# Expert loop software-pipelined one stage deeper: doubled activation buffers and PSUM banks, shared-expert units moved to one bank, and a new hand-over to the shared tail

A Trainium2 kernel in raw Bass, reviewed for correctness before it was run.

## The reference

~~~python
import numpy as np
import jax
import jax.numpy as jnp
def _softmax(x, axis=-1):
    return jax.nn.softmax(x, axis=axis)
def _gelu(x):
    return jax.nn.gelu(x, approximate=True)
def _silu(x):
    return jax.nn.silu(x)
def _sigmoid(x):
    return jax.nn.sigmoid(x)
def _layernorm(x, axis=-1, eps=1e-05):
    m = jnp.mean(x, axis=axis, keepdims=True)
    v = jnp.var(x, axis=axis, keepdims=True)
    return (x - m) / jnp.sqrt(v + eps)
def _scatter_add(tgt, idx, src, axis=0):
    return tgt.at[idx].add(src)
def _segment_sum(src, seg, n):
    return jax.ops.segment_sum(src, seg, n)
kernel_name = 'mk_xattn_ffn_d1_seqx_r8_1b0d84'
def setup_inputs(seed: int=0):
    np.random.seed(seed)
    _w = jnp.asarray
    def _rec_inputs():
        import jax
        import jax.numpy as jnp
        _rk = jax.random.key(seed)
        x = -0.0005207 + 1.001 * jax.random.normal(jax.random.fold_in(_rk, 1), (64, 64, 256), jnp.float32)
        _lenS = 64 - jax.random.randint(jax.random.fold_in(_rk, 7), (64,), 0, max(1, 64 // 4) + 1, jnp.int32)
        _lenS2 = 64 - jax.random.randint(jax.random.fold_in(_rk, 8), (64,), 0, max(1, 64 // 4) + 1, jnp.int32)
        _ctx_2048P = jax.random.normal(jax.random.fold_in(_rk, 12), (64, 16, 256), jnp.float32)
        _ctx_2048c = jax.random.dirichlet(jax.random.fold_in(_rk, 512), 0.3 * jnp.ones((16,), jnp.float32), (64, 64))
        _ctx_2048t = jnp.einsum('bsk,bkd->bsd', _ctx_2048c, _ctx_2048P)
        _ctx_2048t = _ctx_2048t * jax.lax.rsqrt(jnp.mean(jnp.square(_ctx_2048t)) + 1e-12) * 0.953939
        ctx_2048 = -5.72187e-05 + 0.999849 * (_ctx_2048t + 0.3 * jax.random.normal(jax.random.fold_in(_rk, 612), (64, 64, 256), jnp.float32))
        _validS = jnp.arange(64)[None, :] < _lenS[:, None]
        _validS2 = jnp.arange(64)[None, :] < _lenS2[:, None]
        _causal = jnp.tril(jnp.ones((64, 64), dtype=bool))
        mask_BxSx4224_bf0 = jnp.logical_not(jnp.ones((64, 64, 528), dtype=bool))
        return (x, ctx_2048, mask_BxSx4224_bf0)
    x, ctx_2048, mask_BxSx4224_bf0 = _rec_inputs()
    def _L0_xattn_setup():
        import jax, jax.numpy as jnp
        import numpy as np
        import math
        DIM = 256
        B, Q_LEN, KV_LEN = (8, 128, 512)
        key = jax.random.key(seed)
        ks = jax.random.split(key, 8)
        x = jax.random.normal(ks[0], (B, Q_LEN, DIM), dtype=jnp.float32)
        mask = jnp.zeros((B, Q_LEN, KV_LEN + Q_LEN), dtype=bool)
        k_cache = jax.random.normal(ks[1], (B, KV_LEN, DIM), dtype=jnp.float32)
        v_cache = jax.random.normal(ks[2], (B, KV_LEN, DIM), dtype=jnp.float32)
        scale = 1.0 / math.sqrt(DIM)
        wq = jax.random.normal(ks[3], (DIM, DIM), dtype=jnp.float32) * scale
        wk = jax.random.normal(ks[4], (DIM, DIM), dtype=jnp.float32) * scale
        wv = jax.random.normal(ks[5], (DIM, DIM), dtype=jnp.float32) * scale
        wo = jax.random.normal(ks[6], (DIM, DIM), dtype=jnp.float32) * scale
        return {'x': x, 'mask': mask, 'k_cache': k_cache, 'v_cache': v_cache, 'wq': wq, 'wk': wk, 'wv': wv, 'wo': wo}
    _L0_xattn_all = _L0_xattn_setup()
    _L0_xattn_in = {k: v for k, v in _L0_xattn_all.items() if k in ('wq', 'wk', 'wv', 'wo')}
    del _L0_xattn_all
    def _L0_ffn_setup():
        import jax, jax.numpy as jnp
        import numpy as np
        B, S, H = (1, 128, 256)
        E, F, FS = (32, 96, 512)
        TOP_K = 4
        SCALE = 0.02
        key = jax.random.key(seed)
        ks = jax.random.split(key, 9)
        return {'hidden_states': jax.random.normal(ks[0], (B, S, H), jnp.float32), 'router_weight': jax.random.normal(ks[1], (E, H), jnp.float32) * SCALE, 'w_gate': jax.random.normal(ks[2], (E, H, F), jnp.float32) * SCALE, 'w_up': jax.random.normal(ks[3], (E, H, F), jnp.float32) * SCALE, 'w_down': jax.random.normal(ks[4], (E, F, H), jnp.float32) * SCALE, 'sw_gate': jax.random.normal(ks[5], (H, FS), jnp.float32) * SCALE, 'sw_up': jax.random.normal(ks[6], (H, FS), jnp.float32) * SCALE, 'sw_down': jax.random.normal(ks[7], (FS, H), jnp.float32) * SCALE, 'sgate_w': jax.random.normal(ks[8], (H, 1), jnp.float32) * SCALE}
    _L0_ffn_all = _L0_ffn_setup()
    _L0_ffn_in = {k: v for k, v in _L0_ffn_all.items() if k in ('router_weight', 'w_gate', 'w_up', 'w_down', 'sw_gate', 'sw_up', 'sw_down', 'sgate_w')}
    del _L0_ffn_all
    return {'x': x, 'ctx_2048': ctx_2048, 'mask_BxSx4224_bf0': mask_BxSx4224_bf0, 'L0_xattn_wq': _L0_xattn_in['wq'], 'L0_xattn_wk': _L0_xattn_in['wk'], 'L0_xattn_wv': _L0_xattn_in['wv'], 'L0_xattn_wo': _L0_xattn_in['wo'], 'L0_ffn_router_weight': _L0_ffn_in['router_weight'], 'L0_ffn_w_gate': _L0_ffn_in['w_gate'], 'L0_ffn_w_up': _L0_ffn_in['w_up'], 'L0_ffn_w_down': _L0_ffn_in['w_down'], 'L0_ffn_sw_gate': _L0_ffn_in['sw_gate'], 'L0_ffn_sw_up': _L0_ffn_in['sw_up'], 'L0_ffn_sw_down': _L0_ffn_in['sw_down'], 'L0_ffn_sgate_w': _L0_ffn_in['sgate_w']}
def reference(x, ctx_2048, mask_BxSx4224_bf0, L0_xattn_wq, L0_xattn_wk, L0_xattn_wv, L0_xattn_wo, L0_ffn_router_weight, L0_ffn_w_gate, L0_ffn_w_up, L0_ffn_w_down, L0_ffn_sw_gate, L0_ffn_sw_up, L0_ffn_sw_down, L0_ffn_sgate_w):
    import jax
    import jax.numpy as jnp
    def _L0_xattn_ref(x, mask, k_cache, v_cache, wq, wk, wv, wo):
        import jax, jax.numpy as jnp
        import numpy as np
        import math
        DIM = 256
        B, Q_LEN, KV_LEN = (8, 128, 512)
        q = jnp.einsum('bsd,ed->bse', x, wq)
        k_new = jnp.einsum('bsd,ed->bse', x, wk)
        v_new = jnp.einsum('bsd,ed->bse', x, wv)
        k = jnp.concatenate([k_cache, k_new], axis=1)
        v = jnp.concatenate([v_cache, v_new], axis=1)
        scale = 1.0 / math.sqrt(q.shape[-1])
        scores = jnp.einsum('bqd,bkd->bqk', q, k) * scale
        attn = jax.nn.softmax(scores, axis=-1)
        out = jnp.einsum('bqk,bkd->bqd', attn, v)
        return jnp.einsum('bqd,ed->bqe', out, wo)
    def _L0_ffn_ref(hidden_states, router_weight, w_gate, w_up, w_down, sw_gate, sw_up, sw_down, sgate_w):
        import jax, jax.numpy as jnp
        import numpy as np
        B, S, H = (1, 128, 256)
        E, F, FS = (32, 96, 512)
        TOP_K = 4
        SCALE = 0.02
        b, s, h = hidden_states.shape
        x = hidden_states.reshape(-1, h)
        T = x.shape[0]
        logits = x @ router_weight.T
        probs = jax.nn.softmax(logits.astype(jnp.float32), axis=-1)
        topv, topi = jax.lax.top_k(probs, TOP_K)
        topv = topv / jnp.sum(topv, axis=-1, keepdims=True)
        topv = topv.astype(probs.dtype)
        combine = jnp.zeros((T, E), probs.dtype).at[jnp.arange(T)[:, None], topi].add(topv)
        g = jnp.einsum('th,ehf->etf', x, w_gate)
        u = jnp.einsum('th,ehf->etf', x, w_up)
        act = jax.nn.silu(g) * u
        out = jnp.einsum('te,etf,efh->th', combine, act, w_down)
        shared = jax.nn.silu(x @ sw_gate) * (x @ sw_up) @ sw_down
        out = out + jax.nn.sigmoid(x @ sgate_w) * shared
        return out.reshape(b, s, h)
    x = x + _L0_xattn_ref(_layernorm(x, axis=-1), mask_BxSx4224_bf0, ctx_2048, ctx_2048, L0_xattn_wq, L0_xattn_wk, L0_xattn_wv, L0_xattn_wo)
    x = x + _L0_ffn_ref(_layernorm(x, axis=-1), L0_ffn_router_weight, L0_ffn_w_gate, L0_ffn_w_up, L0_ffn_w_down, L0_ffn_sw_gate, L0_ffn_sw_up, L0_ffn_sw_down, L0_ffn_sgate_w)
    return x
_drawn_inputs = setup_inputs
def setup_inputs(seed=0):
    import zlib
    import numpy as np
    out = dict(_drawn_inputs(seed))
    spreads = {}
    factors = {'L0_ffn_router_weight': 8.0,
     'L0_ffn_w_gate': 8.0,
     'L0_ffn_w_up': 8.0,
     'L0_ffn_w_down': 8.0,
     'L0_ffn_sw_gate': 4.911,
     'L0_ffn_sw_up': 4.829,
     'L0_ffn_sw_down': 4.861,
     'L0_ffn_sgate_w': 8.0}
    for name, (base, spread) in spreads.items():
        noise = np.random.default_rng([zlib.crc32(name.encode()), seed]).standard_normal(out[name].shape)
        drawn = base * np.exp(spread * noise) if base else spread * noise
        out[name] = jnp.asarray(drawn.astype(out[name].dtype))
    for name, factor in factors.items():
        out[name] = (out[name] * factor).astype(out[name].dtype)
    return out
~~~

## The kernel before

This version passed the check below.

Parts that the change does not touch are left out, as marked.

~~~python
from contextlib import ExitStack
import numpy as np
import concourse.bass as bass
from concourse import mybir
ALU = mybir.AluOpType
ACT = mybir.ActivationFunctionType
AXIS = mybir.AxisListType
F32 = mybir.dt.float32
F32R = mybir.dt.float32r
BF16 = mybir.dt.bfloat16
F16 = mybir.dt.float16
I32 = mybir.dt.int32
U32 = mybir.dt.uint32
P = 128
D = 256
DC = D // P
SEQ = 64
EXPERTS = 32
TOP = 4
F = 96
FS = 512
EPS = 1e-5
SCALE = 1.0 / 16.0
ROW = D + 2 * TOP
RING = 6
BLOCK_SCATTERS = 2 * TOP
def build_xattn_moe(nc, x, ctx, ctx_t, wq_t, wk_t, wv_t, wo_t, router_t, w_gate_up, w_down,
# ... lines 28 to 34 left out
    GT = 4
    FB = FS // P
    EARLY = 3
    SENT_A_STEP = 7
    DOWNS = 4
    YR = 4
# ... lines 41 to 47 left out
    with ExitStack() as stack:
        def sb(name, shape, dt=F32):
            return stack.enter_context(nc.sbuf_tensor(name, shape, dt))
        def sem(name):
            return stack.enter_context(nc.semaphore(name))
        def under(*parts):
            with ExitStack() as passing:
                return [passing.enter_context(nc.sbuf_tensor(name, [P, words], dt))
# ... lines 56 to 80 left out
        (w_plain,) = under(("w_plain", 4 * 512, F32))
        act_t = sb("act_t", [P, FB, 512])
        w_att = [by_chunk(w_plain, n) for n in range(4)]
        w_hi_all, w_lo_all = under(("w_hi_all", 4 * 512, F32R), ("w_lo_all", 4 * 512, F32R))
        arena2 = sb("arena2", [P, 4096])
        w_hi = [by_chunk(w_hi_all, n) for n in range(4)]
        w_lo = [by_chunk(w_lo_all, n) for n in range(4)]
        gt = [arena2[:, 512 * n:512 * n + 512].rearrange("p (s c q) -> p s c q", s=2, c=DC)
              for n in range(2)]
        down_e = [arena2[:, 1024 + 512 * n:1536 + 512 * n].rearrange("p (s d) -> p s d", s=2)
                  for n in range(DOWNS)]
        gate_e = arena2[:, 3072:3264].rearrange("p (s f) -> p s f", s=2)
        act_e = arena2[:, 3264:3456].rearrange("p (s f) -> p s f", s=2)
        act_et = arena2[0:F, 3456:3712].rearrange("p (s q) -> p s q", s=2)
        tile_owner = arena2[:, 3712:3712 + slot_tiles]
        tile_at = arena2[0:EXPERTS, 1024:1024 + slot_tiles]
        tile_here = arena2[0:EXPERTS, 1024 + slot_tiles:1024 + 2 * slot_tiles]
        tile_from = arena2[0:EXPERTS, 1536:1536 + slot_tiles]
        tile_new = arena2[0:EXPERTS, 1536 + slot_tiles:1536 + 2 * slot_tiles]
        tile_named = arena2[:, 2048:2048 + slot_tiles]
        rows = sb("rows", [P, RING, 2, ROW])
        no_row = rows[:, RING - 1, 0, :]
# ... lines 103 to 126 left out
        before = sb("before", [P, P], F16)
        ones_h = sb("ones_h", [P, P], F16)
        onehot = sb("onehot", [P, 2, TOP, EXPERTS], F16)
        chosen = [sb(f"chosen{n}", [P, 2, EXPERTS], F16) for n in range(2)]
        taken = [sb(f"taken{n}", [P, 2, EXPERTS], F16) for n in range(2)]
        slot_prod = sb("slot_prod", [P, 2, TOP, EXPERTS])
        slot = sb("slot", [P, tiles, TOP], I32)
        upto = sb("upto", [EXPERTS, EXPERTS])
        ones_e = sb("ones_e", [EXPERTS, P])
        region = sb("region", [EXPERTS, 1])
        lane = sb("lane", [EXPERTS, 1])
        lanes_after = sb("lanes_after", [P, 1])
        slot_no = sb("slot_no", [P, slot_tiles])
# ... lines 140 to 152 left out
        psum = [stack.enter_context(nc.psum_tensor(f"bank{i}", [P, 512], F32)) for i in range(8)]
        b_t, b_q, b_k, b_v, b_s, b_p, b_o, b_y = psum
        logit_view = b_p[:, 0:2 * (EXPERTS + 1)].rearrange("p (j e) -> p j e", j=2)
        pos_view = b_q[:, 0:2 * EXPERTS].rearrange("p (j e) -> p j e", j=2)
        count_view = b_p[0:EXPERTS, 400:401]
        ends_view = b_p[0:EXPERTS, 404:405]
        from_view, new_view = b_p[:, 0:slot_tiles], b_p[:, slot_tiles:2 * slot_tiles]
        gt_banks = (b_t, b_p)
        gu_view = b_q[:, 0:4 * F].rearrange("p (s f) -> p s f", s=2)
        gate_banks, up_banks, sum_banks = (b_q, b_s), (b_k, b_v), (b_y, b_o)
        S = {n: sem(n) for n in (
            "consts", "dve_consts", "no_rows", "shared_w", "expert_w", "down_w",
            "x_stats", "x_moments", "x_var", "x_rstd", "xn_ready", "xnt_psum", "xnt_ready", "xnt_lo_ready",
            "w_hi_ready", "w_lo_ready",
            "q_psum", "qt_ready", "k_psum", "kt_ready", "v_psum", "v_ready",
            "scores_psum", "negmax_ready", "probs_ready", "probst_psum", "probst_ready",
            "o_psum", "ot_ready", "ot_lo_ready", "y_psum", "rinv_ready", "attended",
            "h_stats_s", "h_moments_s", "h_var_s", "h_rstd_s", "hn_ready", "hnt_psum", "hnt_ready",
            "logits_psum", "logits_ready", "named_ready", "breath", "top_val_ready", "top_idx_ready",
            "onehot_ready", "chosen_ready", "taken_ready", "pos_psum", "pos_read", "slot_ready",
            "count_psum", "ends_psum", "table_psum", "route_dve", "route_act", "tables_ready",
            "gt_psum", "gt_ready", "gu_psum", "gate_e_ready", "act_e_ready",
            "act_et_psum", "act_et_ready", "down_psum", "down_ready",
            "meant_ready", "meant_no_ready", "back_to_ready", "back_ready",
            "sg_psum", "su_psum", "silu_ready", "shared_act", "shared_psum", "shared_added",
            "pick_step", "out_done")}
        w_in = [sem(f"{w}_in") for w in ("wq", "wk", "wv", "wo", "router")]
        x_in = [sem(f"x_in{u}") for u in range(2)]
        ctx_in = [sem(f"ctx_in{u}") for u in range(2)]
        ctxt_in = [sem(f"ctxt_in{u}") for u in range(2)]
        rows_sent = [sem(f"rows_sent{u}") for u in range(RING)]
# ... lines 184 to 186 left out
        AMID, BEHIND = EARLY, EARLY + 1
        POOL_CONSTS = 17
        IDENT_MADE = 5
        WARMING = 24
        WARMING_ON = 3
        DVE_CONSTS = 2
        MARK = {"diffs": 1, "padded": 5, "from": 14, "gate_den": 18}
# ... lines 194 to 196 left out
        def there(b):
            return 0 <= b < blocks
        def tile_of(t):
            return resid[:, t, :]
        def unit_after(pair):
            k = (pair - 4) // 6
            return k if (pair - 4) % 6 == 0 and 0 <= k < 2 * FB + GT else None
        TURNS = ((0, 1, 0, 3), (1, 1, 0, 3), (1, 1, 0, 2), (1, 1, 1, 0))
        assert len(TURNS) == groups - BEHIND and sum(map(sum, TURNS)) == tiles // 2
        def weighed_by(g, f):
            done = sum(map(sum, TURNS[:max(g - BEHIND, 0)]))
            return done + (sum(TURNS[g - BEHIND][:f + 1]) if g >= BEHIND else 0)
        block = stack.enter_context(nc.Block())
        @block.sync
        def _(sp):
# ... lines 212 to 225 left out
            for n in range(-2, blocks):
# ... lines 227 to 239 left out
                if n == 5:
                    sp.dma_start(ws_d[:, :, :], sw_down).then_inc(S["shared_w"], 16)
                if n >= 0:
                    e = EXPERTS // blocks
                    sp.dma_start(w_gu[:, :, e * n:e * n + e, :], w_gate_up[:, :, e * n:e * n + e, :]) \
                        .then_inc(S["expert_w"], 16)
            sp.wait_ge(S["y_psum"], blocks)
            sp.dma_start(w_dn, w_down).then_inc(S["down_w"], 16)
            sp.wait_ge(S["tables_ready"], 1)
            for u in range(RING):
                sp.wait_ge(rows_sent[u], 16 * BLOCK_SCATTERS * len(range(u, blocks, RING)))
            for pair in range(pairs):
                u = pair % RING
# ... lines 253 to 259 left out
                for s in range(2):
                    sp.dma_start(rows[:, u, s, :], sent[bass.ds(at[s], P), :]) \
                        .then_inc(tile_in[u], 16)
            sp.wait_ge(S["down_psum"], pairs)
            for u in range(DOWNS):
                sp.wait_ge(down_sent[u], 32 * (pairs // DOWNS))
            for i in range(tiles // 2):
                wait(sp, "pick_step", 2 * TOP * (i - YR + 1))
# ... lines 268 to 270 left out
            for t in range(tiles - GT, tiles):
                sp.wait_ge(S["shared_added"], t + 1)
                sp.dma_start(out_v[:, t, :], tile_of(t)).then_inc(S["out_done"], 16)
            sp.wait_ge(S["out_done"], 16 * (groups - 1 + GT))
        @block.gpsimd
        def _(pool):
            c = S["consts"]
            pool.memset(ident[:, :], 0.0).then_inc(c, 1)
            pool.memset(before[:, :], 1.0).then_inc(c, 1)
            pool.memset(upto[:, :], 1.0).then_inc(c, 1)
# ... lines 281 to 306 left out
            def inverse_root(b, mo, mo_sem, var, var_sem, rs, rs_sem):
                wait(pool, mo_sem, b + 1)
                pool.tensor_scalar(var[:, :], mo[:, :, 1], EPS, None, ALU.add).then_inc(S[var_sem], 1)
                wait(pool, var_sem, b + 1)
                pool.tensor_tensor(rs[:, :], var[:, :], neg_half[:, :], ALU.pow) \
# ... lines 312 to 324 left out
            def send():
# ... lines 326 to 332 left out
                pool.indirect_dma_start(
                    out=sent,
                    out_offset=bass.IndirectOffsetOnAxis(ap=slot[:, 2 * b + j, k:k + 1], axis=0),
                    in_=rows[:, u, j, :], in_offset=None).then_inc(rows_sent[u], 16)
            def breathe(times):
                for _ in range(times):
                    wait(pool, "breath", breaths[0] - len(pause) + 1)
# ... lines 340 to 360 left out
            while sent_now[0] < len(sends):
                send()
                breathe(3)
            for pair in range(pairs):
                u = pair % DOWNS
                wait(pool, "back_ready", pair // 2 + 1)
                wait(pool, "down_ready", pair + 1)
                for s in range(2):
                    t = 2 * pair + s
                    pool.indirect_dma_start(
                        out=returned,
                        out_offset=bass.IndirectOffsetOnAxis(ap=back[:, t:t + 1], axis=0),
                        in_=down_e[u][:, s, :], in_offset=None).then_inc(down_sent[u], 16)
                    breathe(3)
        @block.scalar
        def _(act):
            for w, src, there_sem in zip((*w_att, wr[:, :, :]), (wq_t, wk_t, wv_t, wo_t, router_t), w_in):
                act.dma_start(w, src.rearrange("(c p) e -> p c e", p=P)).then_inc(there_sem, 16)
            act.wait_ge(S["dve_consts"], DVE_CONSTS)
            act.activation(first_exp[:, :], first_exp[:, :], ACT.Exp)
            def weight_hi(n):
                act.wait_ge(w_in[n], 16)
                act.copy(w_hi[n], w_att[n]).then_inc(S["w_hi_ready"], 1)
            def shared_silu(g, f):
                wait(act, "shared_psum", g)
                wait(act, "sg_psum", FB * g + f + 1)
                act.activation(act_t[:, f, :], gate_banks[f % 2][:, :], ACT.Silu) \
                    .then_inc(S["silu_ready"], 1)
            weight_hi(0)
            weight_hi(1)
            for n in range(-1, blocks + 2):
                if there(n + 1):
                    wait(act, "v_psum", n + 1)
# ... lines 394 to 419 left out
                if there(n - 1):
                    wait(act, "y_psum", n - 1)
                    wait(act, "o_psum", n)
                    act.copy(ot_hi.rearrange("p c t -> p (c t)"), b_o[:, :]).then_inc(S["ot_ready"], 1)
                if there(n + 1):
                    wait(act, "k_psum", n + 2)
                    act.copy(kt.rearrange("p c t -> p (c t)"), b_k[:, :]).then_inc(S["kt_ready"], 1)
                if there(n - 2):
                    b = n - 2
# ... lines 429 to 431 left out
                if there(n + 1):
# ... lines 433 to 435 left out
                    act.copy(v_sb[b % 2].rearrange("p j d -> p (j d)"), b_v[:, :]) \
                        .then_inc(S["v_ready"], 1)
                if there(n - 2):
                    b = n - 2
# ... lines 440 to 444 left out
            act.activation(gate_den[:, :], logits[:, :, EXPERTS], ACT.Exp, scale=-1.0) \
                .then_inc(S["route_act"], 1)
            for g in range(1, EARLY):
                for f in range(FB):
                    shared_silu(g, f)
            def expert_gt(pair):
                wait(act, "gu_psum", pair - 1)
                wait(act, "gt_psum", pair + 1)
                act.copy(gt[pair % 2].rearrange("p s c q -> p (s c q)"), gt_banks[pair % 2][:, :]) \
                    .then_inc(S["gt_ready"], 1)
            def expert_silu(pair):
                wait(act, "act_e_ready", pair)
                wait(act, "gu_psum", pair + 1)
                act.activation(gate_e, gu_view[:, :, 0:F], ACT.Silu).then_inc(S["gate_e_ready"], 1)
            expert_gt(0)
            expert_gt(1)
            for pair in range(pairs):
                expert_silu(pair)
                if pair + 2 < pairs:
                    expert_gt(pair + 2)
                k = unit_after(pair - 1)
                if k is not None and k < 2 * FB and k % 2 == 0:
                    wait(act, "sg_psum", FB * AMID + k // 2 + 1)
                    act.activation(act_t[:, k // 2, :], b_s[:, :], ACT.Silu).then_inc(S["silu_ready"], 1)
            def store(g):
                act.wait_ge(S["pick_step"], TOP * GT * (g + 1))
                act.wait_ge(S["shared_added"], GT * (g + 1))
                act.dma_start(out_v[:, GT * g:GT * (g + 1), :], resid[:, GT * g:GT * (g + 1), :]) \
                    .then_inc(S["out_done"], 16)
            stored = 0
# ... lines 475 to 485 left out
        def _(pe):
# ... lines 487 to 492 left out
            pe.wait_ge(S["dve_consts"], DVE_CONSTS)
            def three_products(out_view, column, stationary, moving, late_sem=None, count=0):
                terms = [(0, 0), (0, 1), (1, 0)] if column else [(0, 0), (1, 0), (0, 1)]
                for n, (s_part, m_part) in enumerate(terms):
                    if n == 2 and late_sem is not None:
                        wait(pe, late_sem, count)
                    for c in range(DC):
                        last = pe.matmul(out_view, stationary(s_part, c), moving(m_part, c),
                                         start=(n == 0 and c == 0), stop=(n == 2 and c == DC - 1))
                return last
            def shared_products(g, f, bank, first_column, done):
                at = first_column + P * f
                for c in range(DC):
                    last = pe.matmul(bank[:, :], ws_gu[:, c, at:at + P],
                                     hnt[:, c, 512 * g:512 * g + 512],
                                     start=(c == 0), stop=(c == DC - 1))
                last.then_inc(S[done], 1)
            def shared_gate_up(g, f):
                wait(pe, "silu_ready", FB * g + f - 1)
                shared_products(g, f, gate_banks[f % 2], 0, "sg_psum")
                wait(pe, "shared_act", FB * g + f - 1)
                shared_products(g, f, up_banks[f % 2], FS, "su_psum")
            def shared_down(g):
                wait(pe, "shared_added", GT * g)
                for f in range(FB):
                    wait(pe, "shared_act", FB * g + f + 1)
                    for t in range(GT):
                        last = pe.matmul(sum_banks[t // 2][:, 256 * (t % 2):256 * (t % 2) + 256],
                                         act_t[:, f, P * t:P * t + P], ws_d[:, f, :],
                                         start=(f == 0 and t % 2 == 0),
                                         stop=(f == FB - 1 and t % 2 == 1))
                last.then_inc(S["shared_psum"], 1)
            def projection(b, n, bank, name):
                w = (w_hi[n], w_lo[n])
                if b == 0:
# ... lines 528 to 535 left out
            for n in range(-1, blocks + 3):
# ... lines 537 to 561 left out
                if there(n - 1):
# ... lines 563 to 565 left out
                    for j in range(2):
                        for s in range(2):
                            at = 256 * j + P * s
                            last = pe.transpose(b_p[:, at:at + P], probs[:, j, s, :], ident[:, :])
                    last.then_inc(S["probst_psum"], 1)
                wait(pe, "pos_read", min(n - 3, blocks))
                if there(n + 1):
                    projection(n + 1, 0, b_q, "q_psum")
                if n == blocks - 1:
                    pe.wait_ge(S["shared_w"], 16 * (DC + 1))
                if n >= blocks - 1:
                    shared_gate_up(0, n - blocks + 1)
                if there(n - 1):
                    b = n - 1
                    u = b % 2
                    wait(pe, "probst_ready", b + 1)
                    wait(pe, "v_ready", b + 1)
                    pe.wait_ge(ctx_in[u], 16 * (b // 2 + 1))
                    for c in range(DC):
                        for j in range(2):
                            at = 256 * c + P * j
                            for s, values in enumerate((ctx_sb[u], v_sb[u])):
                                last = pe.matmul(b_o[:, at:at + P], values[:, j, P * c:P * c + P],
                                                 probst[:, j, s, :], start=(s == 0), stop=(s == 1))
                    last.then_inc(S["o_psum"], 1)
# ... lines 591 to 613 left out
                if there(n + 1):
                    b = n + 1
                    wait(pe, "v_ready", b)
                    if b == 0:
                        pe.wait_ge(S["w_lo_ready"], 3)
# ... lines 619 to 635 left out
                if there(n - 3):
# ... lines 637 to 639 left out
                    wait(pe, "taken_ready", 2 * b + 1)
                    wait(pe, "qt_ready", min(n + 2, blocks))
                    wait(pe, "silu_ready", n - blocks + 2 if (n - blocks) % 2 else n - blocks + 1)
                    where = b_q[:, 0:2 * EXPERTS]
                    pe.matmul(where, before[:, :], chosen[u][:, :, :].rearrange("p j e -> p (j e)"),
                              start=True, stop=False)
                    pe.matmul(where, ones_h[:, :], taken[u][:, :, :].rearrange("p j e -> p (j e)"),
                              start=False, stop=True).then_inc(S["pos_psum"], 1)
            wait(pe, "taken_ready", 2 * blocks)
            pe.matmul(count_view, taken[blocks % 2][:, 0, :], ones_h[:, 0:1], start=True, stop=True) \
                .then_inc(S["count_psum"], 1)
# ... lines 651 to 664 left out
            pe.wait_ge(S["tables_ready"], 4)
            pe.wait_ge(S["expert_w"], 16 * blocks)
            pe.wait_ge(S["down_w"], 16)
            def expert_transpose(pair, halves=(0, 1)):
# ... lines 669 to 671 left out
                for s in halves:
                    for c in range(DC):
                        at = 256 * s + P * c
                        last = pe.transpose(gt_banks[pair % 2][:, at:at + P],
                                            rows[:, u, s, P * c:P * c + P], ident[:, :])
                if 1 in halves:
                    last.then_inc(S["gt_psum"], 1)
            def experts_of(pair):
                _, values = nc.values_load_multi_w_load_instructions(
                    tile_expert[0:1, 2 * pair:2 * pair + 2], engines=[mybir.EngineType.PE],
                    min_val=0, max_val=EXPERTS - 1,
                    skip_runtime_bounds_check_because="a tile's first row over the rows of a region "
                                                      "is the number of an expert")
                return values
            def expert_up(pair, e):
                wait(pe, "gt_ready", pair + 1)
                wait(pe, "act_e_ready", pair)
                for s in range(2):
                    for c in range(DC):
                        last = pe.matmul(gu_view[:, s, :], gt[pair % 2][:, s, c, :],
                                         w_gu[:, c, bass.ds(e[s], 1), :].rearrange("p e f -> p (e f)"),
                                         start=(c == 0), stop=(c == DC - 1))
                last.then_inc(S["gu_psum"], 1)
            def expert_act_transpose(pair):
                wait(pe, "act_e_ready", pair + 1)
                for s in range(2):
                    last = pe.transpose(b_v[0:F, P * s:P * s + P], act_e[:, s, :], ident[:, :])
                last.then_inc(S["act_et_psum"], 1)
            def expert_down(pair, e):
                wait(pe, "down_ready", pair)
                wait(pe, "act_et_ready", pair + 1)
                for s in range(2):
                    last = pe.matmul(b_k[:, 256 * s:256 * s + 256], act_et[:, s, :],
                                     w_dn[:, bass.ds(e[s], 1), :].rearrange("p e d -> p (e d)"),
                                     start=True, stop=True)
                last.then_inc(S["down_psum"], 1)
            def shared_unit(k):
                g, f, t = AMID, k // 2, k - 2 * FB
                if t >= 0:
                    wait(pe, "shared_act", FB * g + FB)
                    for f in range(FB):
                        last = pe.matmul(sum_banks[t // 2][:, 256 * (t % 2):256 * (t % 2) + 256],
                                         act_t[:, f, P * t:P * t + P], ws_d[:, f, :],
                                         start=(f == 0), stop=(f == FB - 1))
                    if t == GT - 1:
                        last.then_inc(S["shared_psum"], 1)
                elif k % 2 == 0:
                    wait(pe, "shared_psum", g)
                    wait(pe, "silu_ready", FB * g + f)
                    shared_products(g, f, b_s, 0, "sg_psum")
                else:
                    wait(pe, "shared_added", GT * g)
                    wait(pe, "shared_act", FB * g + f)
                    shared_products(g, f, b_o, FS, "su_psum")
            expert_transpose(0)
            expert_transpose(1)
            e = [experts_of(0), experts_of(1)]
            expert_up(0, e[0])
            for pair in range(pairs):
                ahead = pair + 2 < pairs
                if ahead:
                    e.append(experts_of(pair + 2))
                    expert_transpose(pair + 2, halves=(0,))
                if pair > 0:
                    expert_down(pair - 1, e[pair - 1])
                expert_act_transpose(pair)
                if ahead:
                    expert_transpose(pair + 2, halves=(1,))
                if pair + 1 < pairs:
                    expert_up(pair + 1, e[pair + 1])
                if unit_after(pair) is not None:
                    shared_unit(unit_after(pair))
            expert_down(pairs - 1, e[pairs - 1])
            pe.wait_ge(S["down_ready"], pairs)
            for g in range(BEHIND, groups):
                for f in range(FB):
                    shared_gate_up(g, f)
                shared_down(g)
        @block.vector
        def _(dve):
            dve.memset(first_exp[:, :], 0.0).then_inc(S["dve_consts"], 1)
            dve.memset(probs.rearrange("p j s k -> p (j s k)"), 0.0).then_inc(S["dve_consts"], 1)
            def row_stats(b, st, st_sem):
                for j in range(2):
                    last = dve.bn_stats(st[:, j, :], tile_of(2 * b + j))
                last.then_inc(S[st_sem], 1)
            def row_moments(b, st, st_sem, mo, mo_sem):
# ... lines 759 to 766 left out
            def normalize(b, mo, rs, dst, done):
                for j in range(2):
                    last = dve.tensor_scalar(dst[:, j, 0:D], tile_of(2 * b + j), mo[:, j, 0:1],
                                             rs[:, j:j + 1], ALU.subtract, ALU.mult)
                last.then_inc(S[done], 1)
            def shared_mul(g, f):
                wait(dve, "silu_ready", FB * g + f + 1)
                wait(dve, "su_psum", FB * g + f + 1)
                dve.tensor_tensor(act_t[:, f, :], up_banks[f % 2][:, :], act_t[:, f, :], ALU.mult) \
                    .then_inc(S["shared_act"], 1)
            def shared_add(g):
                wait(dve, "shared_psum", g + 1)
                for t in range(GT):
                    tile = tile_of(GT * g + t)
                    dve.scalar_tensor_tensor(
                        tile, sum_banks[t // 2][:, 256 * (t % 2):256 * (t % 2) + 256],
                        shared_gate[:, GT * g + t:GT * g + t + 1], tile, ALU.mult, ALU.add) \
                        .then_inc(S["shared_added"], 1)
            for n in range(-2, blocks + 3):
                if there(n - 1):
                    wait(dve, "probs_ready", n)
                    wait(dve, "attended", n - 1)
                    dve.reciprocal(rinv[:, :], rowsum[:, :]).then_inc(S["rinv_ready"], 1)
                if there(n):
                    wait(dve, "scores_psum", n + 1)
                    scores = b_s[:, :].rearrange("p (j s k) -> p j s k", j=2, s=2)
                    for h in range(2):
                        part = slice(SEQ * h, SEQ * h + SEQ)
# ... lines 795 to 827 left out
                if there(n - 3):
                    b = n - 3
                    wait(dve, "onehot_ready", b + 1)
                    with nc.allow_low_precision(reason="sums of 0 and 1, exact in float16"):
                        dve.tensor_reduce(chosen[b % 2][:, :, :],
                                          onehot[:, :, :, :].rearrange("p t k e -> p t e k"),
                                          AXIS.X, ALU.add).then_inc(S["chosen_ready"], 1)
                if there(n + 2):
                    row_moments(n + 2, stats, "x_stats", moments, "x_moments")
                if there(n - 3):
# ... lines 838 to 840 left out
                    dve.tensor_tensor(taken[b % 2][:, 1, :], taken[b % 2][:, 0, :],
                                      chosen[b % 2][:, 0, :], ALU.add).then_inc(S["taken_ready"], 1)
                if there(n - 1):
                    wait(dve, "ot_ready", n)
# ... lines 845 to 847 left out
                if there(n - 3):
                    b = n - 3
                    wait(dve, "taken_ready", 2 * b + 1)
                    dve.tensor_tensor(taken[(b + 1) % 2][:, 0, :], taken[b % 2][:, 1, :],
                                      chosen[b % 2][:, 1, :], ALU.add).then_inc(S["taken_ready"], 1)
                if there(n + 2):
                    wait(dve, "xnt_psum", n + 2)
# ... lines 855 to 886 left out
                if there(n - 3):
                    b = n - 3
                    wait(dve, "pos_read", b + 1)
                    with nc.allow_low_precision(reason="one whole number and zeros"):
                        dve.tensor_reduce(slot[:, 2 * b:2 * b + 2, :], slot_prod[:, :, :, :], AXIS.X,
                                          ALU.add).then_inc(S["slot_ready"], 1)
                if there(n - 1):
                    row_moments(n - 1, h_stats, "h_stats_s", h_moments, "h_moments_s")
# ... lines 895 to 902 left out
            made = [0]
            def made_by(ins, mark=None):
                ins.then_inc(S["route_dve"], 1)
                made[0] += 1
# ... lines 907 to 956 left out
            dve.scalar_tensor_tensor(tile_owner, new_view, lanes_after[:, :], tile_named,
                                     ALU.is_gt, ALU.mult).then_inc(S["tables_ready"], 1)
            dve.wait_ge(S["route_act"], 2)
            made_by(dve.tensor_reduce(top_sum[:, :], combine[:, :, :], AXIS.X, ALU.add))
            n = made_by(dve.tensor_scalar(gate_den[:, :], gate_den[:, :], 1.0, None, ALU.add))
            after(n)
            n = made_by(dve.reciprocal(shared_gate[:, :], gate_den[:, :]))
            made_by(dve.reciprocal(top_sum[:, :], top_sum[:, :]), "gate_den")
            after(made[0])
            made_by(dve.tensor_tensor(combine[:, :, :], combine[:, :, :],
                                      top_sum[:, :].unsqueeze(2).broadcast_to([P, tiles, TOP]),
                                      ALU.mult))
            shared_add(0)
            for g in range(1, EARLY):
                for f in range(2 if g == 1 else 0, FB):
                    shared_mul(g, f)
                if g + 1 < EARLY:
                    shared_add(g)
            dve.wait_ge(S["tables_ready"], 4)
            def expert_act(pair):
                wait(dve, "gate_e_ready", pair + 1)
                wait(dve, "act_et_psum", pair)
                dve.tensor_tensor(act_e, gu_view[:, :, F:2 * F], gate_e, ALU.mult) \
                    .then_inc(S["act_e_ready"], 1)
            def expert_act_copy(pair):
                wait(dve, "down_psum", pair)
                wait(dve, "act_et_psum", pair + 1)
                dve.tensor_copy(act_et.rearrange("p s q -> p (s q)"), b_v[0:F, 0:2 * P]) \
                    .then_inc(S["act_et_ready"], 1)
            def expert_down_copy(pair):
                u = pair % DOWNS
                if pair >= DOWNS:
                    dve.wait_ge(down_sent[u], 32 * (pair // DOWNS))
                wait(dve, "down_psum", pair + 1)
                dve.tensor_copy(down_e[u].rearrange("p s d -> p (s d)"), b_k[:, :]) \
                    .then_inc(S["down_ready"], 1)
            def back_of(half, step):
# ... lines 994 to 1004 left out
                if step == 1:
                    wait(dve, "meant_ready", half + 1)
                    wait(dve, "back_ready", half)
                    dve.tensor_tensor(meant_no[:, :, :], meant[:, :, :], meta[:, :, TOP:2 * TOP],
                                      ALU.mult).then_inc(S["meant_no_ready"], 1)
                if step == 2:
                    wait(dve, "meant_no_ready", half + 1)
                    dve.tensor_reduce(back_to[:, :], meant_no[:, :, :], AXIS.X, ALU.add) \
                        .then_inc(S["back_to_ready"], 1)
                if step == 3:
                    wait(dve, "back_to_ready", half + 1)
                    dve.tensor_tensor(back[:, first:first + 4], back_to[:, :],
                                      slot_no[:, first:first + 4], ALU.max) \
                        .then_inc(S["back_ready"], 1)
            for pair in range(pairs):
                expert_act(pair)
                if pair % 2 == 0:
                    back_of(pair // 2, 0)
                if pair > 0:
                    expert_down_copy(pair - 1)
                if pair % 2 == 0:
                    back_of(pair // 2, 1)
                expert_act_copy(pair)
                if pair % 2 == 0:
                    back_of(pair // 2, 2)
                    back_of(pair // 2, 3)
                if pair == 2:
                    shared_add(EARLY - 1)
                k = unit_after(pair - 1)
                if k is not None and k < 2 * FB and k % 2 == 1:
                    f = k // 2
                    wait(dve, "silu_ready", FB * AMID + f + 1)
                    wait(dve, "su_psum", FB * AMID + f + 1)
                    dve.tensor_tensor(act_t[:, f, :], b_o[:, :], act_t[:, f, :], ALU.mult) \
                        .then_inc(S["shared_act"], 1)
                if k == 2 * FB + GT - 1:
                    shared_add(AMID)
            expert_down_copy(pairs - 1)
            def weigh(i, g):
                wait(dve, "shared_added", GT * g)
                dve.wait_ge(picked_in[i % YR], 16 * (i // YR + 1))
                for k in range(TOP):
                    for j in range(2):
                        t = 2 * i + j
                        tile = tile_of(t)
                        if k > 0:
                            wait(dve, "pick_step", 2 * TOP * i + 2 * (k - 1) + j + 1)
                        dve.scalar_tensor_tensor(tile, picked[i % YR][:, j, k, :],
                                                 combine[:, t, k:k + 1], tile, ALU.mult, ALU.add) \
                            .then_inc(S["pick_step"], 1)
            weighed = 0
# ... lines 1056 to 1063 left out
_OUT = ((64, 64, 256), "float32")
def kernel(x, ctx_2048, mask_BxSx4224_bf0, L0_xattn_wq, L0_xattn_wk, L0_xattn_wv, L0_xattn_wo,
# ... lines 1066 to 1093 left out
    args = {name: nc.dram_tensor(name, a.shape, mybir.dt.from_np(a.dtype), kind="ExternalInput").ap()
            for name, a in arrays.items()}
    tokens = xs.shape[0]
    sent = nc.dram_tensor("sent", (EXPERTS * tokens, ROW), F32, kind="Internal").ap()
    returned = nc.dram_tensor("returned", (2 * tokens * TOP + EXPERTS * P, width), F32, kind="Internal").ap()
    out = nc.dram_tensor("out", (tokens, width), F32, kind="ExternalOutput").ap()
# ... lines 1100 to 1103 left out
~~~

## The change

The change lets TensorE run the up product of pair p+1, the activation transpose of pair p-1 and the down product of pair p-2 in trip p, so it no longer waits on the chain through ScalarE and VectorE. `gu_views`, `act_e`, `act_et` and `act_et_banks` become two deep, with the second `act_et` laid over the retired `slot_prod`. The mid group's shared-expert work keeps only `b_s`, with its own semaphore `unit_psum` and one addition per tile. The first shared products of group `BEHIND` are slipped between the last expert down products, and the pool's pauses after each return scatter are dropped.

~~~diff
--- before.py
+++ after.py
@@ -88,11 +88,10 @@
         gt = [arena2[:, 512 * n:512 * n + 512].rearrange("p (s c q) -> p s c q", s=2, c=DC)
               for n in range(2)]
         down_e = [arena2[:, 1024 + 512 * n:1536 + 512 * n].rearrange("p (s d) -> p s d", s=2)
                   for n in range(DOWNS)]
-        gate_e = arena2[:, 3072:3264].rearrange("p (s f) -> p s f", s=2)
-        act_e = arena2[:, 3264:3456].rearrange("p (s f) -> p s f", s=2)
-        act_et = arena2[0:F, 3456:3712].rearrange("p (s q) -> p s q", s=2)
+        act_e = [arena2[:, 3072 + 192 * n:3264 + 192 * n].rearrange("p (s f) -> p s f", s=2)
+                 for n in range(2)]
         tile_owner = arena2[:, 3712:3712 + slot_tiles]
         tile_at = arena2[0:EXPERTS, 1024:1024 + slot_tiles]
         tile_here = arena2[0:EXPERTS, 1024 + slot_tiles:1024 + 2 * slot_tiles]
         tile_from = arena2[0:EXPERTS, 1536:1536 + slot_tiles]
@@ -129,8 +128,10 @@
         onehot = sb("onehot", [P, 2, TOP, EXPERTS], F16)
         chosen = [sb(f"chosen{n}", [P, 2, EXPERTS], F16) for n in range(2)]
         taken = [sb(f"taken{n}", [P, 2, EXPERTS], F16) for n in range(2)]
         slot_prod = sb("slot_prod", [P, 2, TOP, EXPERTS])
+        act_et = [arena2[0:F, 3456:3712].rearrange("p (s q) -> p s q", s=2),
+                  slot_prod[0:F, :, :, :].rearrange("p j k e -> p (j k e)").rearrange("p (s q) -> p s q", s=2)]
         slot = sb("slot", [P, tiles, TOP], I32)
         upto = sb("upto", [EXPERTS, EXPERTS])
         ones_e = sb("ones_e", [EXPERTS, P])
         region = sb("region", [EXPERTS, 1])
@@ -157,10 +158,11 @@
         count_view = b_p[0:EXPERTS, 400:401]
         ends_view = b_p[0:EXPERTS, 404:405]
         from_view, new_view = b_p[:, 0:slot_tiles], b_p[:, slot_tiles:2 * slot_tiles]
         gt_banks = (b_t, b_p)
-        gu_view = b_q[:, 0:4 * F].rearrange("p (s f) -> p s f", s=2)
-        gate_banks, up_banks, sum_banks = (b_q, b_s), (b_k, b_v), (b_y, b_o)
+        gu_views = [bank[:, 0:4 * F].rearrange("p (s f) -> p s f", s=2) for bank in (b_q, b_o)]
+        act_et_banks = (b_v, b_y)
+        gate_banks, up_banks, sum_banks = (b_q, b_s), (b_v, b_k), (b_y, b_o)
         S = {n: sem(n) for n in (
             "consts", "dve_consts", "no_rows", "shared_w", "expert_w", "down_w",
             "x_stats", "x_moments", "x_var", "x_rstd", "xn_ready", "xnt_psum", "xnt_ready", "xnt_lo_ready",
             "w_hi_ready", "w_lo_ready",
@@ -173,9 +175,9 @@
             "count_psum", "ends_psum", "table_psum", "route_dve", "route_act", "tables_ready",
             "gt_psum", "gt_ready", "gu_psum", "gate_e_ready", "act_e_ready",
             "act_et_psum", "act_et_ready", "down_psum", "down_ready",
             "meant_ready", "meant_no_ready", "back_to_ready", "back_ready",
-            "sg_psum", "su_psum", "silu_ready", "shared_act", "shared_psum", "shared_added",
+            "sg_psum", "su_psum", "silu_ready", "shared_act", "shared_psum", "unit_psum", "shared_added",
             "pick_step", "out_done")}
         w_in = [sem(f"{w}_in") for w in ("wq", "wk", "wv", "wo", "router")]
         x_in = [sem(f"x_in{u}") for u in range(2)]
         ctx_in = [sem(f"ctx_in{u}") for u in range(2)]
@@ -200,8 +202,10 @@
             return resid[:, t, :]
         def unit_after(pair):
             k = (pair - 4) // 6
             return k if (pair - 4) % 6 == 0 and 0 <= k < 2 * FB + GT else None
+        def sums_until(g):
+            return g - (1 if g > AMID else 0)
         TURNS = ((0, 1, 0, 3), (1, 1, 0, 3), (1, 1, 0, 2), (1, 1, 1, 0))
         assert len(TURNS) == groups - BEHIND and sum(map(sum, TURNS)) == tiles // 2
         def weighed_by(g, f):
             done = sum(map(sum, TURNS[:max(g - BEHIND, 0)]))
@@ -370,9 +374,8 @@
                     pool.indirect_dma_start(
                         out=returned,
                         out_offset=bass.IndirectOffsetOnAxis(ap=back[:, t:t + 1], axis=0),
                         in_=down_e[u][:, s, :], in_offset=None).then_inc(down_sent[u], 16)
-                    breathe(3)
         @block.scalar
         def _(act):
             for w, src, there_sem in zip((*w_att, wr[:, :, :]), (wq_t, wk_t, wv_t, wo_t, router_t), w_in):
                 act.dma_start(w, src.rearrange("(c p) e -> p c e", p=P)).then_inc(there_sem, 16)
@@ -381,9 +384,9 @@
             def weight_hi(n):
                 act.wait_ge(w_in[n], 16)
                 act.copy(w_hi[n], w_att[n]).then_inc(S["w_hi_ready"], 1)
             def shared_silu(g, f):
-                wait(act, "shared_psum", g)
+                wait(act, "shared_psum", sums_until(g))
                 wait(act, "sg_psum", FB * g + f + 1)
                 act.activation(act_t[:, f, :], gate_banks[f % 2][:, :], ACT.Silu) \
                     .then_inc(S["silu_ready"], 1)
             weight_hi(0)
@@ -452,11 +455,12 @@
                 wait(act, "gt_psum", pair + 1)
                 act.copy(gt[pair % 2].rearrange("p s c q -> p (s c q)"), gt_banks[pair % 2][:, :]) \
                     .then_inc(S["gt_ready"], 1)
             def expert_silu(pair):
-                wait(act, "act_e_ready", pair)
+                wait(act, "act_et_psum", pair - 1)
                 wait(act, "gu_psum", pair + 1)
-                act.activation(gate_e, gu_view[:, :, 0:F], ACT.Silu).then_inc(S["gate_e_ready"], 1)
+                act.activation(act_e[pair % 2], gu_views[pair % 2][:, :, 0:F], ACT.Silu) \
+                    .then_inc(S["gate_e_ready"], 1)
             expert_gt(0)
             expert_gt(1)
             for pair in range(pairs):
                 expert_silu(pair)
@@ -506,13 +510,17 @@
                     last = pe.matmul(bank[:, :], ws_gu[:, c, at:at + P],
                                      hnt[:, c, 512 * g:512 * g + 512],
                                      start=(c == 0), stop=(c == DC - 1))
                 last.then_inc(S[done], 1)
-            def shared_gate_up(g, f):
+            def shared_gate(g, f):
                 wait(pe, "silu_ready", FB * g + f - 1)
                 shared_products(g, f, gate_banks[f % 2], 0, "sg_psum")
+            def shared_up(g, f):
                 wait(pe, "shared_act", FB * g + f - 1)
                 shared_products(g, f, up_banks[f % 2], FS, "su_psum")
+            def shared_gate_up(g, f):
+                shared_gate(g, f)
+                shared_up(g, f)
             def shared_down(g):
                 wait(pe, "shared_added", GT * g)
                 for f in range(FB):
                     wait(pe, "shared_act", FB * g + f + 1)
@@ -572,8 +580,9 @@
                 if there(n + 1):
                     projection(n + 1, 0, b_q, "q_psum")
                 if n == blocks - 1:
                     pe.wait_ge(S["shared_w"], 16 * (DC + 1))
+                    wait(pe, "v_ready", blocks)
                 if n >= blocks - 1:
                     shared_gate_up(0, n - blocks + 1)
                 if there(n - 1):
                     b = n - 1
@@ -684,68 +693,78 @@
                                                       "is the number of an expert")
                 return values
             def expert_up(pair, e):
                 wait(pe, "gt_ready", pair + 1)
-                wait(pe, "act_e_ready", pair)
+                wait(pe, "act_e_ready", pair - 1)
                 for s in range(2):
                     for c in range(DC):
-                        last = pe.matmul(gu_view[:, s, :], gt[pair % 2][:, s, c, :],
+                        last = pe.matmul(gu_views[pair % 2][:, s, :], gt[pair % 2][:, s, c, :],
                                          w_gu[:, c, bass.ds(e[s], 1), :].rearrange("p e f -> p (e f)"),
                                          start=(c == 0), stop=(c == DC - 1))
                 last.then_inc(S["gu_psum"], 1)
             def expert_act_transpose(pair):
                 wait(pe, "act_e_ready", pair + 1)
+                wait(pe, "act_et_ready", pair - 1)
                 for s in range(2):
-                    last = pe.transpose(b_v[0:F, P * s:P * s + P], act_e[:, s, :], ident[:, :])
+                    last = pe.transpose(act_et_banks[pair % 2][0:F, P * s:P * s + P],
+                                        act_e[pair % 2][:, s, :], ident[:, :])
                 last.then_inc(S["act_et_psum"], 1)
             def expert_down(pair, e):
                 wait(pe, "down_ready", pair)
                 wait(pe, "act_et_ready", pair + 1)
                 for s in range(2):
-                    last = pe.matmul(b_k[:, 256 * s:256 * s + 256], act_et[:, s, :],
+                    last = pe.matmul(b_k[:, 256 * s:256 * s + 256], act_et[pair % 2][:, s, :],
                                      w_dn[:, bass.ds(e[s], 1), :].rearrange("p e d -> p (e d)"),
                                      start=True, stop=True)
                 last.then_inc(S["down_psum"], 1)
             def shared_unit(k):
                 g, f, t = AMID, k // 2, k - 2 * FB
                 if t >= 0:
                     wait(pe, "shared_act", FB * g + FB)
+                    wait(pe, "shared_added", GT * g + t)
                     for f in range(FB):
-                        last = pe.matmul(sum_banks[t // 2][:, 256 * (t % 2):256 * (t % 2) + 256],
-                                         act_t[:, f, P * t:P * t + P], ws_d[:, f, :],
+                        last = pe.matmul(b_s[:, 0:256], act_t[:, f, P * t:P * t + P], ws_d[:, f, :],
                                          start=(f == 0), stop=(f == FB - 1))
-                    if t == GT - 1:
-                        last.then_inc(S["shared_psum"], 1)
+                    last.then_inc(S["unit_psum"], 1)
                 elif k % 2 == 0:
                     wait(pe, "shared_psum", g)
                     wait(pe, "silu_ready", FB * g + f)
+                    wait(pe, "shared_act", FB * g + f)
                     shared_products(g, f, b_s, 0, "sg_psum")
                 else:
-                    wait(pe, "shared_added", GT * g)
-                    wait(pe, "shared_act", FB * g + f)
-                    shared_products(g, f, b_o, FS, "su_psum")
+                    wait(pe, "silu_ready", FB * g + f + 1)
+                    shared_products(g, f, b_s, FS, "su_psum")
             expert_transpose(0)
             expert_transpose(1)
             e = [experts_of(0), experts_of(1)]
             expert_up(0, e[0])
+            pe.wait_ge(S["shared_added"], GT * EARLY)
             for pair in range(pairs):
                 ahead = pair + 2 < pairs
                 if ahead:
                     e.append(experts_of(pair + 2))
                     expert_transpose(pair + 2, halves=(0,))
                 if pair > 0:
-                    expert_down(pair - 1, e[pair - 1])
-                expert_act_transpose(pair)
+                    expert_act_transpose(pair - 1)
                 if ahead:
                     expert_transpose(pair + 2, halves=(1,))
                 if pair + 1 < pairs:
                     expert_up(pair + 1, e[pair + 1])
+                if pair > 1:
+                    expert_down(pair - 2, e[pair - 2])
                 if unit_after(pair) is not None:
                     shared_unit(unit_after(pair))
+            expert_act_transpose(pairs - 1)
+            pe.wait_ge(S["shared_added"], GT * BEHIND)
+            shared_gate(BEHIND, 0)
+            expert_down(pairs - 2, e[pairs - 2])
+            shared_gate(BEHIND, 1)
             expert_down(pairs - 1, e[pairs - 1])
+            shared_up(BEHIND, 0)
             pe.wait_ge(S["down_ready"], pairs)
+            shared_up(BEHIND, 1)
             for g in range(BEHIND, groups):
-                for f in range(FB):
+                for f in range(2 if g == BEHIND else 0, FB):
                     shared_gate_up(g, f)
                 shared_down(g)
         @block.vector
         def _(dve):
@@ -774,9 +793,9 @@
                 wait(dve, "su_psum", FB * g + f + 1)
                 dve.tensor_tensor(act_t[:, f, :], up_banks[f % 2][:, :], act_t[:, f, :], ALU.mult) \
                     .then_inc(S["shared_act"], 1)
             def shared_add(g):
-                wait(dve, "shared_psum", g + 1)
+                wait(dve, "shared_psum", sums_until(g) + 1)
                 for t in range(GT):
                     tile = tile_of(GT * g + t)
                     dve.scalar_tensor_tensor(
                         tile, sum_banks[t // 2][:, 256 * (t % 2):256 * (t % 2) + 256],
@@ -972,17 +991,18 @@
                     shared_mul(g, f)
                 if g + 1 < EARLY:
                     shared_add(g)
             dve.wait_ge(S["tables_ready"], 4)
+            shared_add(EARLY - 1)
             def expert_act(pair):
                 wait(dve, "gate_e_ready", pair + 1)
-                wait(dve, "act_et_psum", pair)
-                dve.tensor_tensor(act_e, gu_view[:, :, F:2 * F], gate_e, ALU.mult) \
-                    .then_inc(S["act_e_ready"], 1)
+                dve.tensor_tensor(act_e[pair % 2], gu_views[pair % 2][:, :, F:2 * F], act_e[pair % 2],
+                                  ALU.mult).then_inc(S["act_e_ready"], 1)
             def expert_act_copy(pair):
-                wait(dve, "down_psum", pair)
+                wait(dve, "down_psum", pair - 1)
                 wait(dve, "act_et_psum", pair + 1)
-                dve.tensor_copy(act_et.rearrange("p s q -> p (s q)"), b_v[0:F, 0:2 * P]) \
+                dve.tensor_copy(act_et[pair % 2].rearrange("p s q -> p (s q)"),
+                                act_et_banks[pair % 2][0:F, 0:2 * P]) \
                     .then_inc(S["act_et_ready"], 1)
             def expert_down_copy(pair):
                 u = pair % DOWNS
                 if pair >= DOWNS:
@@ -1015,31 +1035,38 @@
                     wait(dve, "back_to_ready", half + 1)
                     dve.tensor_tensor(back[:, first:first + 4], back_to[:, :],
                                       slot_no[:, first:first + 4], ALU.max) \
                         .then_inc(S["back_ready"], 1)
+            def unit_add(t):
+                wait(dve, "unit_psum", t + 1)
+                tile = tile_of(GT * AMID + t)
+                dve.scalar_tensor_tensor(tile, b_s[:, 0:256], shared_gate[:, GT * AMID + t:GT * AMID + t + 1],
+                                         tile, ALU.mult, ALU.add).then_inc(S["shared_added"], 1)
             for pair in range(pairs):
                 expert_act(pair)
                 if pair % 2 == 0:
                     back_of(pair // 2, 0)
-                if pair > 0:
-                    expert_down_copy(pair - 1)
+                if pair > 2:
+                    expert_down_copy(pair - 3)
                 if pair % 2 == 0:
                     back_of(pair // 2, 1)
-                expert_act_copy(pair)
+                if pair > 0:
+                    expert_act_copy(pair - 1)
                 if pair % 2 == 0:
                     back_of(pair // 2, 2)
                     back_of(pair // 2, 3)
-                if pair == 2:
-                    shared_add(EARLY - 1)
                 k = unit_after(pair - 1)
                 if k is not None and k < 2 * FB and k % 2 == 1:
                     f = k // 2
                     wait(dve, "silu_ready", FB * AMID + f + 1)
                     wait(dve, "su_psum", FB * AMID + f + 1)
-                    dve.tensor_tensor(act_t[:, f, :], b_o[:, :], act_t[:, f, :], ALU.mult) \
+                    dve.tensor_tensor(act_t[:, f, :], b_s[:, :], act_t[:, f, :], ALU.mult) \
                         .then_inc(S["shared_act"], 1)
-                if k == 2 * FB + GT - 1:
-                    shared_add(AMID)
+                if k is not None and k >= 2 * FB:
+                    unit_add(k - 2 * FB)
+            expert_down_copy(pairs - 3)
+            expert_act_copy(pairs - 1)
+            expert_down_copy(pairs - 2)
             expert_down_copy(pairs - 1)
             def weigh(i, g):
                 wait(dve, "shared_added", GT * g)
                 dve.wait_ge(picked_in[i % YR], 16 * (i // YR + 1))
~~~

## The check

The check is the build for the chip, then a run in the instruction-level simulator with its race detector on. The run must end, and the outputs must be finite and agree with the reference within bounds. The ways it can end:

A. it passes
B. a data race: two accesses to the same memory (SBUF, PSUM or DRAM) that nothing orders, a PSUM bank conflict among them
C. a semaphore race: a wait that different increments can meet, or an increment or clear that is not ordered with a wait and can change what the wait sees
D. deadlock or hang: instructions wait on each other for ever, whether the build finds the cycle, the simulator stops, or the run times out
E. NaN or inf turns up in an output or on the way
F. wrong values: finite, but they differ from the reference by more than the check allows
G. a read of memory that was never written or still holds another tile's data, or an access out of bounds
H. the build refuses the kernel: no space, an operand or instruction that the hardware rules do not allow, or a check of the builder such as low-precision accumulation
I. the chip stops the program with an error

## The review, before the run

The constants that the loops use are 16 blocks, 32 tiles, 8 groups and 80 pairs, with `EARLY` = `AMID` = 3 and `BEHIND` = 4. Units fall after pairs 4, 10, …, 70.

**Expert buffers, pair q**
- `act_e[q%2]` is written by ScalarE after `wait(act, "act_et_psum", pair - 1)`, so the transpose of q-2 has read it. VectorE multiplies in place after `gate_e_ready`. Safe.
- `gu_views` (`b_q`, `b_o`): `expert_up(q)` waits for `act_e_ready` q-1. The product of q-2 has then read its up half, and the silu before it has read the gate half.
- `act_et_banks` (`b_v`, `b_y`): the transpose of q waits for `act_et_ready` q-1, which is the copy of q-2.
- `act_et[q%2]`: the copy waits for `down_psum` q-1, so the down product of q-2 has read it.
- `b_k`: `expert_down(q)` waits for `down_ready` q, as before.

**`slot_prod` as `act_et[1]`**
- It holds 2·4·32 = 256 fp32 per partition, exactly 2·128.
- The last reduce raises `slot_ready`. The scatters, `rows_sent`, tile loads, transposes, up product and silu all lie between that and the copy of pair 1, so the reuse is ordered across engines.

**Deadlock**
- TensorE trip p needs `act_e_ready` p. That comes from VectorE trip p-1, which needs the up product issued in TensorE trip p-2.
- `expert_down(p-2)` needs `down_ready` p-2 from `expert_down_copy(p-3)` in VectorE trip p. That copy reads a product issued in TensorE trip p-1, and VectorE trip p opens with `expert_act(p)`, whose up product is also from p-1.
- Drain: VectorE runs down copy 77, activation copy 79, then down copies 78 and 79. TensorE runs transpose 79, down 78, down 79. Down 78 needs copy 77. Down 79 needs copy 78 and activation copy 79, which itself needs `down_psum` 78. No cycle.
- Every index from 0 to 79 occurs once.

**Shared units in `b_s`**
- A gate product waits for `silu_ready` 12+f and `shared_act` 12+f. An up product waits for `silu_ready` 13+f, so the gate has been read.
- Sum t waits for `shared_act` 16 and `shared_added` 12+t, so the previous tile's addition has read the bank. `unit_add` waits for `unit_psum` t+1.
- `shared_added` still reaches 16.

**`shared_psum`**
- It no longer counts group 3. `sums_until(4)` = 3, and `shared_add(4)` waits for 4, which is what `shared_down(4)` raises.
- `shared_silu(4, f)` overwrites `act_t`. Its `sg_psum` wait follows `pe.wait_ge(S["shared_added"], GT * BEHIND)`, so the unit sums have finished reading.

**Bank hand-over**
- Entry: `pe.wait_ge(S["shared_added"], GT * EARLY)` frees `b_y` and `b_o` before pair 1's up product and transpose. VectorE now runs `shared_add(EARLY - 1)` before its loop, and nothing that addition needs comes after that TensorE wait.
- Exit: `b_q` and `b_o` are free after `act_e_ready` 80, `b_v` and `b_y` after `act_et_ready` 80, `b_s` after `shared_added` 16, and `b_k` after `down_ready` 80. Each wait stands before the reuse.

**Swapped `up_banks`**
- Group 0's first up product now lands in `b_v` at n = 15. The added `wait(pe, "v_ready", blocks)` covers block 15's evacuation.
- ScalarE makes that copy in its trip 14. From the visible order, it depends on TensorE trip 14, not on later work in trip 15.
- `b_k` is used one trip later than before, after the kt copy.

**Other**
- Pool: the return scatters are still gated by `back_ready` and `down_ready`, and `expert_down_copy` by `down_sent`; the pauses carried no data ordering.
- PSUM flags: each new accumulation finishes before another `start` in its bank, so the Trainium skill's "PSUM — Partial Sum Buffer" rule that a start clears a whole bank's written bits does no harm.
- Shapes and dtypes are unchanged. Arena slices 3072–3456 replace the old pair exactly. Only one semaphore is added.
- Expert registers on TensorE are live one pair longer, ten values instead of eight.

Least trust: the `v_ready` wait and the `b_v` reuse at n = 15, because some neighbouring ScalarE lines are not shown. Register pressure comes next.

Chances: A 0.86, B 0.05, C 0.01, D 0.03, E 0.005, F 0.02, G 0.005, H 0.015, I 0.005.

Forecast: A.

## The result

The version passed the check. It also gave the right result on a Trainium2 chip.

## Why

Both the simulator run with its race detector and a run on a Trainium2 chip succeeded. The printed lines explain how. The slips described below are reasoned from the code and were not run.

**Order of the copies on VectorE.** In trip p VectorE runs `expert_act(p)`, then `expert_down_copy(pair - 3)`, then `expert_act_copy(pair - 1)`. In TensorE trip p come the transpose of p-1, the up product of p+1, and then the down product of p-2. That down product waits for `down_ready` p-2, raised by the copy of p-3 in VectorE trip p. From TensorE the copy needs only the down product of p-3, issued in trip p-1. So each engine waits on work that the other can already reach.

Suppose the copy had kept its old index, `expert_down_copy(pair - 1)`. In VectorE trip p it would stand before `expert_act_copy(pair - 1)`. The down product of p-1 stands in TensorE trip p+1 behind `wait(pe, "act_et_ready", pair + 1)`, which needs that later activation copy. VectorE would wait for TensorE and TensorE for VectorE.

**Entry to the loop.** `pe.wait_ge(S["shared_added"], GT * EARLY)` asks for 12 before TensorE's trip 0. It protects `b_y` and `b_o`, which hold the sums of group 2 and are about to take transposes and up products. It works because `shared_add(EARLY - 1)` moved ahead of VectorE's loop.

Had that addition stayed in VectorE trip 2, it would stand behind `expert_act(1)`. That needs `expert_up(1)`, in TensorE trip 0, behind the wait for 12. This would be a deadlock.

**Two-deep buffers.**
- `wait(act, "act_et_psum", pair - 1)` counts the transposes through pair-2, the last reader of the same `act_e` half. A count one lower would leave that reader to the `gu_psum` wait, whose up product TensorE issues after that transpose.
- `wait(pe, "act_e_ready", pair - 1)` does the same for `gu_views`.
- `wait(pe, "act_et_ready", pair - 1)` does it for `act_et_banks`.
- `wait(dve, "down_psum", pair - 1)` does it for `act_et`.

The second `act_et` fits `slot_prod` exactly: 2·4·32 = 256 words against 2·128.

**One bank for the shared units.** In `b_s`, an up product waits for `silu_ready` 13+f, so ScalarE has read the gate. The next gate waits for `shared_act`, so VectorE has read the up product. Each sum waits for `shared_added` 12+t, so the addition before it has read its sum.

**Counts.** Group 3 no longer raises `shared_psum`. Groups 0 to 2 bring it to 3 and group 4 brings it to 4, and `sums_until(4) + 1` is 4. With the old `g + 1`, `shared_add(4)` would wait for 5. `shared_down(5)`, which raises it to 5, waits on TensorE for `shared_added` 20, which `shared_add(4)` completes. That would hang.

**Exit.** Swapping `up_banks` puts `shared_up(BEHIND, 0)` into `b_v`, whose last copy is covered by the `act_et_ready` wait inside the last down product. `shared_up(BEHIND, 1)` goes to `b_k` only after `pe.wait_ge(S["down_ready"], pairs)`. With the old order of banks, the first of them could overwrite `b_k` before its last copy.

**Swap at n = 15.** The first shared up product now lands in `b_v`, and `wait(pe, "v_ready", blocks)` covers block 15's copy. The later visible wait in that trip asks only for 15.

**Not settled.** Some neighbouring lines are left out, so the evidence does not show whether another wait would also have ordered the `b_v` reuse. It also does not show where group 2's `shared_down` is issued. No run removed a single wait, and how much time the change saves is not shown.

## On a chip

A simulator pass covers one set of inputs. The Trainium skill's "PSUM — Partial Sum Buffer" says that PSUM written-bits left by earlier kernels persist on the chip. The printed accumulations that the change touches open with a start, and the chip run gave the right result, which settles this for that run only.

## The review in hindsight

The forecast was right. The step that decided it was following both engines trip by trip: "That copy reads a product issued in TensorE trip p-1, and VectorE trip p opens with `expert_act(p)`, whose up product is also from p-1." The drain was then walked in the same way, and the shortened `shared_psum` count was carried into group 4.

There are two small gaps. The deadlock part left out the waits inside `shared_unit`. They are harmless, since ScalarE and VectorE serve each unit in the trip after it is issued and the next unit comes six pairs later. The remark that "nothing that addition needs comes after that TensorE wait" leans on `shared_down(2)`, whose call is among lines left out. The review did mark the `b_v` reuse at n = 15 as the place it trusted least, and gave the reason.

## What to carry to other kernels

When a hand-synchronised loop is made one stage deeper, write out each engine's order within a trip and check that every wait is met by work that the other engine can reach without passing that wait, prologue and drain included. For each doubled buffer, confirm that the wait's count reaches the last reader of the same half. When one producer leaves a shared counter, recompute every later threshold on it. When banks swap roles, check their hand-over at both ends of the loop.
